# A change to a kernel

A Trainium2 kernel in raw Bass. Each change is traced through the code before it is run; then its result is given, and at the end why.

## The inputs

From the reference program:

~~~python
kernel_name = 'mk_sandwich_d2_jaxref_r8_529ce3'
~~~

The reference program's inputs, by name, type and shape:

~~~text
L0_attn_x: float32 [2, 1024, 128]
L0_attn_w_rms_mix: float32 [128]
L0_attn_w_rms_ffn: float32 [128]
L0_attn_Wg: float32 [128, 128]
L0_attn_bg: float32 [128]
L0_attn_Wv: float32 [128, 128]
L0_attn_bv: float32 [128]
L0_attn_Wd: float32 [128, 128]
L0_attn_bd: float32 [128]
L0_attn_W_gate: float32 [128, 384]
L0_attn_W_up: float32 [128, 384]
L0_attn_W_out: float32 [384, 128]
L0_ffn_Wqkv: float32 [6, 128, 3072]
L0_ffn_q_scale: float32 [6, 64]
L0_ffn_k_scale: float32 [6, 64]
L0_ffn_Wo: float32 [6, 1024, 128]
L0_ffn_ln_g: float32 [6, 128]
L0_ffn_ln_b: float32 [6, 128]
L0_ffn_W1: float32 [6, 128, 682]
L0_ffn_b1: float32 [6, 682]
L0_ffn_W2: float32 [6, 341, 128]
L0_ffn_b2: float32 [6, 128]
L1_attn_W_qkv: float32 [384, 128]
L1_attn_W_out: float32 [128, 128]
L1_ffn_gate_w: float32 [128, 8]
L1_ffn_Wg: float32 [8, 128, 256]
L1_ffn_Wu: float32 [8, 128, 256]
L1_ffn_Wd: float32 [8, 256, 128]
~~~

## The kernel

This version passes the check below. Parts that the changes do not touch are left out, as marked.

~~~python
import concourse.bass as bass
import numpy as np
from concourse import mybir
from contextlib import ExitStack
F32 = mybir.dt.float32
BF16 = mybir.dt.bfloat16
ALU = mybir.AluOpType
ACT = mybir.ActivationFunctionType
AX = mybir.AxisListType
P = 128
B, S, D = 2, 1024, 128
NT = S // P
HALF = 512
NH = S // HALF
DEPTH, HEADS, DH, WIN = 6, 16, 64, 32
PAIRS = HEADS // 2
CH = 4
CB = NT // CH
KW = WIN + P
# ... lines 20 to 22 left out
NE, EI, TOPK = 8, 256, 128
# ... lines 24 to 27 left out
class Flow:
    def __init__(self, ctx, nc, name):
        self.sem = ctx.enter_context(nc.semaphore(name))
        self.used = 0
    def take(self, n=1):
        self.used += n
        return self.used
    def peek(self, n):
        return self.used + n
    def settle(self, eng):
        if self.used:
            eng.sem_inc(self.sem, -self.used)
        self.used = 0
def mixed_layers_kernel(nc, a, out, stages):
    ctx = ExitStack()
    with ctx:
        def sb(name, shape, dt=F32):
            return ctx.enter_context(nc.sbuf_tensor(name, shape, dt))
# ... lines 46 to 48 left out
        XT = sb("XT", [P, B, S])
        XN = sb("XN", [P, S])
        YT = sb("YT", [P, S])
        NTOK = sb("NTOK", [P, NT, D])
        XS = sb("XS", [P, S])
        ident = sb("ident", [P, P])
        identb = sb("identb", [P, P], BF16)
        bandmask = sb("bandmask", [P, 2, 2, 2 * WIN], BF16)
        minus_half = sb("minus_half", [P, 8])
# ... lines 58 to 63 left out
        WQ = sb("WQ", [P, 2, PAIRS * 384])
        WO = sb("WO", [P, PAIRS, D])
# ... lines 66 to 70 left out
        SIN0 = sb("SIN0", [P, NT, 256])
        COSL = sb("COSL", [P, NT, 256])
        SINL = sb("SINL", [P, NT, 256])
        QKT = sb("QKT", [P, 2, WIN + S])
        XB = sb("XB", [P, CH, 512])
        VS = sb("VS", [P, CH, CB, P])
        SQ = sb("SQ", [P, 2, 8, DH])
        N2 = sb("N2", [P, 2, 8])
        N2G = sb("N2G", [P, 2, 8])
        RN = sb("RN", [P, 2, 8])
# ... lines 81 to 93 stand in the diff
        OTS = BIG[:, :].rearrange("p (h s) -> p h s", h=PAIRS)
        PS = ctx.enter_context(nc.psum_tensor("PS", [P, 8, HALF], F32))
        x_loaded, mask_loaded, stage_a_loaded, tables_loaded, s_out = (
            ctx.enter_context(nc.semaphore(n)) for n in
            ("x_loaded", "mask_loaded", "stage_a_loaded", "tables_loaded", "out_written"))
        def bank_tiles(bank, t):
            return PS[:, bank + t // 4, (t % 4) * P:(t % 4 + 1) * P]
        made = flow("constants_made")
        W3 = BIG[:, 0:3 * D].rearrange("p (k n) -> p k n", k=3)
        WGA = BIG[:, 384:384 + FA]
        WUA = BIG[:, 768:768 + FA]
        WOA = BIG[:, 1152:1152 + FA].rearrange("p (j n) -> p j n", j=3)
        PA = BIG[:, 1536:1541]
        bandmask_f32 = BIG[:, 7168:7168 + 3 * KW].rearrange("p (m k) -> p m k", m=3)
        with nc.Block() as block:
# ... lines 109 to 121 left out
            def _(act):
                act.wait_ge(mask_loaded, 16)
                for g in range(4):
                    rows, keys = slice(WIN * g, WIN * g + WIN), slice(WIN * g, WIN * g + 2 * WIN)
                    tiles = bandmask[rows, :, :, :].rearrange("p v t k -> p (v t) k")
                    nc.scalar.activation(tiles[:, 0, :], bandmask_f32[rows, 0, keys], ACT.Copy)
                    nc.scalar.activation(tiles[:, 1:4, :], bandmask_f32[rows, 1, keys].unsqueeze(1)
                                         .to_broadcast([WIN, 3, 2 * WIN]), ACT.Copy)
            @block.gpsimd
            def _(pool):
                pool.memset(ident[:, :], 0.0).then_inc(made.sem, 1)
                pool.memset(identb[:, :], 0.0).then_inc(made.sem, 1)
                pool.memset(minus_half[:, :], -0.5)
                pool.memset(VS[0:WIN, 0, 0, :], 0.0)
                pool.memset(QKT[:, 1, 0:WIN], 0.0)
# ... lines 137 to 149 left out
        def norm(tokens=None, features=None, rms=False, eps=1e-5, dst=None, scale=None, bias=None,
                 residual=None):
            src = tokens if tokens is not None else (lambda t: bank_tiles(0, t))
            with nc.Block() as block:
# ... lines 154 to 169 left out
                def _(dve):
                    def statistics(tiles):
# ... lines 172 to 179 left out
                        cols = slice(tiles[0], tiles[0] + 4)
                        if rms:
                            nc.vector.tensor_tensor(ms[:, cols], mv[:, cols, 0], mv[:, cols, 0], ALU.mult)\
                                .then_inc(aggr_in.sem, 1)
                            dve.wait_ge(aggr_in.sem, aggr_in.take())
                            nc.vector.scalar_tensor_tensor(ve[:, cols], ms[:, cols], eps, mv[:, cols, 1],
                                                           ALU.add, ALU.add).then_inc(var_in.sem, 1)
                        else:
                            nc.vector.tensor_scalar(ve[:, cols], mv[:, cols, 1], eps, None, ALU.add)\
                                .then_inc(var_in.sem, 1)
                    def normalise(tiles):
                        dve.wait_ge(rstd_in.sem, rstd_in.take())
                        done = ntok_in if dst is not None else res_in
                        for t in tiles:
                            if rms:
                                nc.vector.tensor_scalar(NTOK[:, t, :], src(t), rstd[:, t:t + 1], None,
                                                        ALU.mult).then_inc(done.sem, 1)
                            else:
                                nc.vector.tensor_scalar(NTOK[:, t, :], src(t), mv[:, t, 0:1],
                                                        rstd[:, t:t + 1], ALU.subtract, ALU.mult)\
# ... lines 200 to 204 left out
                    if residual is not None:
                        dve.wait_ge(res_in.sem, res_in.take(NT))
                        nc.vector.tensor_tensor(residual, residual, NTOK[:, :, :], ALU.add)
# ... lines 208 to 218 left out
                def _(act):
                    if dst is not None:
                        for h in range(NH):
                            act.wait_ge(nfeat_in.sem, nfeat_in.take())
                            nc.scalar.activation(dst[:, h * HALF:(h + 1) * HALF], PS[:, 2 + h, :],
                                                 ACT.Identity if bias is not None else ACT.Copy,
# ... lines 225 to 227 left out
        def x_tiles(b):
            return lambda t: X[:, bass.ds(b * NT + t, 1), :].rearrange("p o d -> p (o d)")
        def x_batch(b):
            return X[:, bass.ds(b * NT, NT), :]
        if "A" in stages:
            SIG = BIG[:, 2048:2048 + S]
            TAN = BIG[:, 3072:3072 + S]
            SCA = BIG[:, 4096:4096 + S]
            SCX = BIG[:, 5120:5120 + S]
            X1 = BIG[:, 6144:6144 + S]
            HT = BIG[:, 2048:2048 + 3 * S].rearrange("p (j n) -> p j n", j=3)
            SGA = SQ[:, :, :, :].rearrange("p k a b -> p k (a b)")
            GSA = [r[:, :, :].rearrange("p a b -> p (a b)") for r in (R1, R2)]
# ... lines 241 to 247 left out
            with nc.Fori(0, B) as b:
                norm(tokens=x_tiles(b), dst=XS[:, :])
                norm(features=XS, rms=True, eps=1e-6, dst=XN[:, :], scale=PA[:, 0:1])
                with nc.Block() as block:
# ... lines 252 to 259 left out
                    def _(act):
                        for h in range(NH):
                            cols = slice(h * HALF, (h + 1) * HALF)
# ... lines 263 to 269 left out
                    def _(dve):
                        for h in range(NH):
                            cols = slice(h * HALF, (h + 1) * HALF)
                            dve.wait_ge(gates_act.sem, gates_act.take(2))
                            nc.vector.tensor_tensor(SCX[:, cols], SIG[:, cols], TAN[:, cols], ALU.mult)\
                                .then_inc(scan_in.sem, 1)
                            dve.wait_ge(gates_act.sem, gates_act.take())
                            nc.vector.tensor_scalar(SCA[:, cols], SCA[:, cols], 0.998, 0.001,
                                                    ALU.mult, ALU.add).then_inc(scan_in.sem, 1)
                        dve.wait_ge(scan_in.sem, scan_in.take(4))
                        nc.vector.tensor_tensor_scan(YT[:, :], SCA, SCX, 0.0, ALU.mult, ALU.add)\
                            .then_inc(scan_in.sem, 1)
                        dve.wait_ge(scan_in.sem, scan_in.take())
                        nc.vector.tensor_tensor(X1, YT[:, :], XS[:, :], ALU.add)
# ... lines 284 to 286 left out
                with nc.Block() as block:
                    @block.tensor
                    def _(pe):
                        for h in range(NH):
                            cols = slice(h * HALF, (h + 1) * HALF)
# ... lines 292 to 301 left out
                        for h in range(NH):
                            pe.wait_ge(hidden_in.sem, hidden_in.take(3))
                            for j in range(3):
                                mm = nc.tensor.matmul(PS[:, 4 + h, :], WOA[:, j, :],
                                                      HT[:, j, h * HALF:(h + 1) * HALF],
                                                      start=j == 0, stop=j == 2)
                            mm.then_inc(ffn_in.sem, 1)
# ... lines 309 to 317 left out
                    def _(dve):
                        for i in range(3 * NH):
                            h, j = i // 3, i % 3
                            dve.wait_ge(gates_act.sem, gates_act.take())
                            nc.vector.tensor_tensor(GSA[i % 2], PS[:, 2 * (i % 2), :], SGA[:, i % 2, :],
                                                    ALU.mult).then_inc(silu_in.sem, 1)
                            dve.wait_ge(ups_in.sem, ups_in.take())
                            dve.wait_ge(silu_in.sem, silu_in.take())
                            nc.vector.tensor_tensor(HT[:, j, h * HALF:(h + 1) * HALF], GSA[i % 2],
                                                    PS[:, 2 * (i % 2) + 1, :], ALU.mult)\
                                .then_inc(hidden_in.sem, 1)
                        for h in range(NH):
                            dve.wait_ge(ffn_in.sem, ffn_in.take())
                            nc.vector.tensor_tensor(YT[:, h * HALF:(h + 1) * HALF], PS[:, 4 + h, :],
                                                    X1[:, h * HALF:(h + 1) * HALF], ALU.add)
                        for f in (gates_act, silu_in, ups_in, ffn_in):
                            f.settle(dve)
                norm(features=YT, residual=x_batch(b))
        if "B" in stages:
            XTf = XT[:, :, :].rearrange("p b s -> p (b s)")
            WQf = WQ[:, :, :].rearrange("p k n -> p (k n)")
            BIGf = BIG[:, :]
# ... lines 340 to 349 stand in the diff
            layer_in = flow("layer_weights_in")
            proj_in = flow("qkv_in_psum")
            rot_in = flow("rotation_products_ready")
            sq_in = flow("squares_ready")
            pq_free = flow("qkv_banks_read")
            n2_in = flow("square_norms_ready")
            n2g_in = flow("square_norms_guarded")
            rr_in = flow("rotated_and_rnorm_ready")
            qk_in = flow("rotated_scaled_ready")
            qkt_ps = flow("qk_transposed_in_psum")
# ... lines 360 to 362 left out
            p_in = flow("probabilities_ready")
            ro_in = flow("softmax_sums_inverted")
            pn_in = flow("probabilities_normalised")
# ... lines 366 to 370 left out
            o_ps = flow("attention_out_in_psum")
            o_free = flow("attention_out_copied")
# ... lines 373 to 383 left out
            with nc.Block() as block:
                @block.vector
                def _(dve):
                    for shifted in (XS, YT):
                        nc.vector.memset(shifted[D // 2:P, 0:1], 0.0)
            def shift_tokens(b):
                with nc.Block() as block:
                    @block.vector
                    def _(dve):
                        nc.vector.tensor_copy(XS[0:D // 2, :], XTf[0:D // 2, bass.ds(b * S, S)])
                    @block.scalar
                    def _(act):
                        nc.scalar.activation(XS[D // 2:P, 1:S], XTf[D // 2:P, bass.ds(b * S, S - 1)],
                                             ACT.Copy)
            N = PAIRS * CH
            def run(eng, step, flows):
# ... lines 400 to 413 stand in the diff
                par = (l % 2) * (PAIRS * 384)
                upcoming = (l * B + b + 1) // B % LAYERS
                def window_start(c, g, t):
                    return CB * P * c + P * (g // 2) + 2 * WIN * t + WIN * (g % 2)
                def projection_columns(n, i, first):
                    return bass.ds(par + (n // CH + i) * 384 + first, 256 if first == 0 else 128)
                with nc.Block() as block:
                    @block.sync
                    def _(sp):
                        load_scales(sp, upcoming)
                        def step(n, i):
                            if 0 <= n + 1 < N:
                                c = (n + 1) % CH
                                sp.wait_ge(v_in.sem, v_in.take())
                                sp.dma_start(VS[WIN:P, c, :, :], VX[0:P - WIN, c, :, :])\
                                    .then_inc(vs_dma.sem, 16)
                                if c == 0:
                                    sp.dma_start(VS[0:WIN, 0, 1, :], VX[P - WIN:P, 0, 0, :])\
                                        .then_inc(vs_dma.sem, 16)
                                else:
                                    o = (c - 1) * 512 + P
                                    before = XBf[P - WIN:P, o:o + 768].rearrange("p (j n) -> p j n", j=2)
                                    sp.dma_start(VS[0:WIN, c, :, :], before[:, :, 0:P])\
                                        .then_inc(vs_dma.sem, 16)
                                sp.wait_ge(vs_dma.sem, vs_dma.take(32))
                                sp.sem_inc(vs_in.sem, 1)
                        run(sp, step, [v_in, vs_dma])()
                    @block.tensor
                    def _(pe):
                        def step(n, i):
                            values, probs = 0 <= n + 1 < N, 0 <= n - 2 < N
                            if 0 <= n < N:
                                pe.wait_ge(qk_in.sem, qk_in.take())
                                for k in range(2):
                                    for j in range(CB):
                                        tr = nc.tensor.transpose(TQ[:, (2 * k + j) * P:(2 * k + j + 1) * P],
                                                                 QK[:, n % 2, j, k, :], ident[:, :])
# ... lines 451 to 456 stand in the diff
                                        PB[:, n % 2, 2 * h:2 * h + 2, :].rearrange("p t k -> p (t k)"),
                                        ident[:, :])
                            if values:
                                c = (n + 1) % CH
                                for j in range(CB):
                                    t0 = (CB * c + j) * P
                                    last = nc.tensor.matmul(PX[:, j * P:(j + 1) * P], XS[:, t0:t0 + P],
                                                            WQf[:, projection_columns(n + 1, i, 256)],
# ... lines 465 to 483 stand in the diff
                                for h in range(2):
                                    nc.tensor.matmul(
                                        SC[:, h, 0:P], identb[:, :],
                                        bandmask[:, 0 if c == 0 else 1, :, :].rearrange("p t k -> p (t k)"),
                                        start=True, stop=False)
                                for t in range(2):
                                    for g in range(4):
                                        for h in range(2):
                                            rows = slice(DH * h, DH * h + DH)
                                            t0 = window_start(c, g, t)
                                            mm = nc.tensor.matmul(
                                                SC[WIN * g:WIN * g + WIN, h, DH * t:DH * t + DH],
                                                QKT[rows, 0, WIN + t0:2 * WIN + t0],
# ... lines 497 to 502 stand in the diff
                                pe.sem_inc(v_in.sem, 1)
                            if probs:
                                c = (n - 2) % CH
                                if n - 2 > 0:
                                    pe.wait_ge(o_free.sem, o_free.take())
                                for g in range(4):
                                    for t in range(2):
                                        for h in range(2):
                                            keys = slice(2 * WIN * t, 2 * WIN * t + 2 * WIN)
                                            vals = VX if g % 2 else VS
                                            mm = nc.tensor.matmul(
                                                PO[DH * h:DH * h + DH, t, WIN * g:WIN * g + WIN],
                                                vals[keys, c, g // 2, DH * h:DH * h + DH],
                                                XB[keys, (n + 1) % CH, 256 + P * h + WIN * g:
                                                   256 + P * h + WIN * g + WIN],
                                                start=True, stop=True)
                                mm.then_inc(o_ps.sem, 1)
                        settle = run(pe, step, [qk_in, vs_in, pq_free, pn_in, qkt_in, vp_in, o_free])
                        pe.wait_ge(pq_free.sem, pq_free.take(2))
                        pe.wait_ge(o_free.sem, o_free.take())
                        settle()
                    @block.scalar
# ... lines 525 to 530 stand in the diff
                                nc.scalar.activation(
                                    QKT[:, :, WIN + c * CB * P:WIN + (c + 1) * CB * P],
                                    TQ.rearrange("p (k s) -> p k s", k=2), ACT.Copy).then_inc(qkt_in.sem, 1)
                            if values or probs:
                                cols = slice(0 if values else 256, 512 if probs else 256)
# ... lines 536 to 545 stand in the diff
                                    for t in range(2):
                                        u = 2 * h + t
# ... lines 548 to 617 stand in the diff
            GU = [PS[:, 6:8, :], PS[:, 0:2, :]]
            def feed_forward(b):
                with nc.Block() as block:
                    def tokens_of(h):
                        return [(t, PS[:, 2 + h, (t % 4) * P:(t % 4 + 1) * P])
                                for t in range(4 * h, 4 * h + 4)]
                    @block.tensor
                    def _(pe):
                        def project(h, heads):
                            for hp in heads:
                                mm = nc.tensor.matmul(PS[:, h, :], WO[:, hp, :],
                                                      OTS[:, hp, h * HALF:(h + 1) * HALF],
                                                      start=hp == 0, stop=hp == PAIRS - 1)
                            if hp == PAIRS - 1:
                                mm.then_inc(wo_in.sem, 1)
# ... lines 633 to 643 left out
                        def gate_and_up(i):
                            h, j = i // 3, i % 3
                            cols, w = slice(h * HALF, (h + 1) * HALF), FJ[j]
# ... lines 647 to 651 left out
                            nc.tensor.matmul(GU[i % 2][0:w, 0, :], W1[:, FI + j * P:FI + j * P + w],
                                             XN[:, cols], start=True, stop=True).then_inc(proj_in.sem, 1)
                            nc.tensor.matmul(GU[i % 2][0:w, 1, :], W1[:, j * P:j * P + w],
                                             XN[:, cols], start=True, stop=True).then_inc(sc_in.sem, 1)
                        def down(h):
                            pe.wait_ge(gelu_free.sem, gelu_free.take(3))
                            for j, w in enumerate(FJ):
                                mm = nc.tensor.matmul(PS[:, 2 + h, :], W2[0:w, j, :],
                                                      HB[0:w, j, h * HALF:(h + 1) * HALF],
                                                      start=j == 0, stop=j == 2)
                            mm.then_inc(wo_in.sem, 1)
# ... lines 663 to 681 left out
                    def _(act):
                        def shift(h):
                            act.wait_ge(x_in.sem, x_in.take())
                            first = 1 if h == 0 else 0
                            nc.scalar.activation(
                                YT[D // 2:P, h * HALF + first:(h + 1) * HALF],
                                XTf[D // 2:P, bass.ds(b * S + h * HALF - 1 + first, HALF - first)],
                                ACT.Copy).then_inc(shift_in.sem, 1)
# ... lines 690 to 694 left out
                        def gelu(i):
                            w, j = FJ[i % 3], i % 3
                            act.wait_ge(proj_in.sem, proj_in.take())
                            nc.scalar.activation(GL[i % 2][0:w, :], GU[i % 2][0:w, 0, :], ACT.Gelu,
                                                 bias=PL[0:w, 5 + j:6 + j]).then_inc(nmx_in.sem, 1)
                        nc.scalar.activation(XS[D // 2:P, 1:S], XTf[D // 2:P, bass.ds((b + 1) % B * S, S - 1)],
                                             ACT.Copy)
# ... lines 702 to 710 left out
                        for f in (x_in, nfeat_in, proj_in):
                            f.settle(act)
                    @block.vector
                    def _(dve):
                        def residual(h):
                            dve.wait_ge(wo_in.sem, wo_in.take())
                            cols = bass.ds(b * S + h * HALF, HALF)
                            nc.vector.tensor_tensor(XTf[:, cols], XTf[:, cols], PS[:, h, :], ALU.add)\
                                .then_inc(x_in_dve.sem, 1)
                            dve.wait_ge(x_in_dve.sem, x_in_dve.take())
                            dve.sem_inc(x_in.sem, 1)
                            nc.vector.tensor_copy(YT[0:D // 2, h * HALF:(h + 1) * HALF],
                                                  XTf[0:D // 2, cols]).then_inc(shift_in.sem, 1)
                        def statistics(h):
# ... lines 725 to 731 left out
                            nc.vector.tensor_scalar(ve[:, 4 * h:4 * h + 4], mv[:, 4 * h:4 * h + 4, 1],
                                                    1e-5, None, ALU.add).then_inc(var_in.sem, 1)
# ... lines 734 to 771 left out
                    def _(pool):
                        for h in range(NH):
                            pool.wait_ge(var_in.sem, var_in.take())
                            nc.gpsimd.tensor_tensor(rstd[:, 4 * h:4 * h + 4], ve[:, 4 * h:4 * h + 4],
                                                    minus_half[:, 0:4], ALU.pow).then_inc(rstd_in.sem, 1)
# ... lines 777 to 788 left out
            with nc.Block() as block:
                @block.sync
                def _(sp):
                    load_scales(sp, 0)
                    sp.wait_ge(tables_loaded, 3 * 16)
                    sp.sem_inc(table_in.sem, 1)
                    sp.sem_inc(wq_in.sem, 16)
                    sp.sem_inc(layer_in.sem, SMALL_LOADS)
# ... lines 797 to 836 left out
        if "C" in stages:
            WC = BIG[:, 0:384]
# ... lines 839 to 855 left out
            VM = [r[:, :, :].rearrange("p a b -> p (a b)").rearrange("p (j n) -> p j n", n=P)
# ... lines 857 to 902 left out
            with nc.Fori(0, B) as b:
                norm(tokens=x_tiles(b), dst=XN[:, :])
                with nc.Block() as block:
                    @block.tensor
                    def _(pe):
                        for h in range(NH):
                            mm = nc.tensor.matmul(PS[:, h, :], WC[:, 256:384], XN[:, h * HALF:(h + 1) * HALF],
                                                  start=True, stop=True)
                        mm.then_inc(k_ps.sem, 1)
# ... lines 912 to 946 left out
                    def _(dve):
# ... lines 948 to 962 left out
                        nc.vector.tensor_tensor_scan(ZR, ONES, KE, 0.0, ALU.mult, ALU.add).then_inc(z_in.sem, 1)
# ... lines 964 to 967 left out
                        nc.vector.reciprocal(qr, qsum).then_inc(qs_in.sem, 1)
# ... lines 969 to 977 left out
                        nc.vector.tensor_scalar(XS[:, :], ZR, 1e-9, None, ALU.add).then_inc(z_in.sem, 1)
                        dve.wait_ge(z_in.sem, z_in.take())
                        nc.vector.reciprocal(ZR, XS[:, :]).then_inc(z_in.sem, 1)
# ... lines 981 to 988 left out
                with nc.Block() as block:
                    @block.tensor
                    def _(pe):
                        for t in range(NT + 1):
# ... lines 993 to 995 left out
                            for pair in range(2):
                                if 0 <= t - 1 < NT:
                                    pe.wait_ge(a_in.sem, a_in.take())
                                if t < NT:
                                    for g in (2 * pair, 2 * pair + 1):
                                        mm = nc.tensor.matmul(
# ... lines 1002 to 1004 left out
                                    mm.then_inc(a_ps.sem, 1)
                            if 0 <= t - 1 < NT:
# ... lines 1007 to 1011 left out
                                for j in range(4):
                                    for g in range(4):
                                        rows = slice(32 * g, 32 * g + 32)
                                        mm = nc.tensor.matmul(PS[rows, 5, 0:P], VM[(t - 1) % 2][:, j, rows],
# ... lines 1016 to 1018 left out
                                mm.then_inc(oc_ps.sem, 1)
# ... lines 1020 to 1033 left out
                    def _(dve):
# ... lines 1035 to 1043 left out
                        for t in range(NT):
                            for pair in range(2):
                                g = slice(2 * pair, 2 * pair + 2)
                                dve.wait_ge(a_ps.sem, a_ps.take())
                                if pair == 1 and t + 2 < NT:
                                    dve.sem_inc(qm_used.sem, 1)
# ... lines 1050 to 1066 left out
                    def _(act):
# ... lines 1068 to 1077 left out
                        for t in range(NT + 1):
# ... lines 1079 to 1081 left out
                            if t > 0:
                                act.wait_ge(oc_ps.sem, oc_ps.take())
                                if t + 1 < NT:
                                    act.sem_inc(vm_used.sem, 1)
# ... lines 1086 to 1093 left out
                    def _(pool):
                        for t in range(NT):
                            if t > 1:
                                pool.wait_ge(vm_used.sem, vm_used.take())
                            nc.gpsimd.tensor_tensor(VM[t % 2],
                                                    QV[:, t:t + 1, P:2 * P].to_broadcast([P, 4, P]), CMASK,
                                                    ALU.mult).then_inc(vm_in.sem, 1)
                        vm_used.settle(pool)
                norm(features=YT, residual=x_batch(b))
        if "D" in stages:
            WGU = BIG[:, 0:NE * 2 * EI]
            WD = BIG[:, 4096:4096 + NE * 2 * D]
            GW = BIG[:, 6144:6144 + NE]
# ... lines 1107 to 1120 left out
            ONEHOT_T = COSL[:, 4:8, :].rearrange("p a b -> p (a b)")
# ... lines 1122 to 1125 left out
            SGD, GSD, HD, HTD = SQ[:, 0, 0:4, :].rearrange("p a b -> p (a b)"), R1[:, 0, :], \
# ... lines 1127 to 1168 left out
            with nc.Fori(0, B) as b:
                norm(tokens=x_tiles(b), dst=XN[:, :])
                with nc.Block() as block:
                    @block.tensor
                    def _(pe):
                        for t in range(NT):
                            mm = nc.tensor.matmul(PS[:, 0, NE * t:NE * t + NE], XN[:, t * P:(t + 1) * P], GW,
                                                  start=True, stop=True)
                        mm.then_inc(lg_ps.sem, 1)
# ... lines 1178 to 1184 left out
                    def _(dve):
# ... lines 1186 to 1194 left out
                        nc.vector.tensor_reduce(ve[:, :], LE, AX.X, ALU.add).then_inc(lg_in.sem, 1)
                        dve.wait_ge(lg_in.sem, lg_in.take())
                        nc.vector.reciprocal(rstd[:, :], ve[:, :]).then_inc(lg_in.sem, 1)
# ... lines 1198 to 1202 left out
            with nc.Block() as block:
# ... lines 1204 to 1220 left out
                def _(dve):
# ... lines 1222 to 1239 left out
                    nc.vector.tensor_tensor(RK, AT, SEL, ALU.mult).then_inc(rk_in.sem, 1)
# ... lines 1241 to 1245 left out
            with nc.Fori(0, B) as b:
# ... lines 1247 to 1270 left out
                with nc.Block() as block:
                    @block.tensor
                    def _(pe):
                        def step(n, i):
                            now, coming = 0 <= n, 0 <= n + 1 < NE
                            if coming:
                                pe.wait_ge(hot_in.sem, hot_in.take())
                                for t in range(NT):
                                    mm = nc.tensor.matmul(
                                        PS[:, 2, 0:D + NE], ONEHOT[:, t, :], TOK[:, t, :],
                                        start=t == 0, stop=t == NT - 1)
                                mm.then_inc(ch_ps.sem, 1)
# ... lines 1283 to 1290 left out
                            if coming:
                                which = identb[0:B * NE, bass.ds(b * NE + expert(n + 1, i), 1)]
                                for h in range(NH):
                                    mm = nc.tensor.matmul(PS[:, h, :], which.to_broadcast([B * NE, P]),
                                                          RKB[:, h * HALF:(h + 1) * HALF],
                                                          start=True, stop=True)
                                mm.then_inc(place_ps.sem, 1)
# ... lines 1298 to 1301 left out
                            if now:
                                pe.wait_ge(ht_in.sem, ht_in.take())
                                for k in range(2):
                                    mm = nc.tensor.matmul(PS[:, 5, 0:D], HTD[:, k * P:(k + 1) * P],
                                                          WD[:, bass.ds((expert(n, i) * 2 + k) * D, D)],
                                                          start=k == 0, stop=k == 1)
                                mm.then_inc(dn_ps.sem, 1)
# ... lines 1309 to 1313 left out
                            if now:
                                pe.wait_ge(oe_in.sem, oe_in.take())
                                for t in range(NT):
                                    mm = nc.tensor.matmul(bank_tiles(6, t), ONEHOT_T[:, t * P:(t + 1) * P],
                                                          OE, start=False, stop=False,
                                                          skip_group_check=True)
                                mm.then_inc(hott_used.sem, 1)
# ... lines 1321 to 1328 left out
                    def _(act):
                        def step(n, i):
# ... lines 1331 to 1334 left out
                            if coming:
                                act.wait_ge(ch_ps.sem, ch_ps.take())
                                act.sem_inc(hot_used.sem, 1)
                                nc.scalar.activation(CHOSEN[(n + 1) % 2], PS[:, 2, 0:D + NE], ACT.Copy)\
                                    .then_inc(ch_in.sem, 1)
                            if now:
                                act.wait_ge(ht_ps.sem, ht_ps.take())
                                nc.scalar.activation(HTD, PS[:, 5, 0:EI], ACT.Copy).then_inc(ht_in.sem, 1)
# ... lines 1343 to 1346 left out
                            if now:
                                act.wait_ge(dn_ps.sem, dn_ps.take())
                                nc.scalar.activation(OE, PS[:, 5, 0:D], ACT.Copy).then_inc(oe_in.sem, 1)
                        run(act, step, [up_ps, ch_ps, ht_ps, cht_ps, dn_ps])
                    @block.vector
                    def _(dve):
                        def step(n, i):
                            if 0 <= n:
# ... lines 1355 to 1358 left out
                                nc.vector.scalar_tensor_tensor(HD, PS[:, 4, EI:2 * EI],
                                                               CHOSEN[n % 2][:, bass.ds(D + expert(n, i), 1)],
                                                               GSD,
                                                               ALU.mult, ALU.mult).then_inc(hd_in.sem, 1)
# ... lines 1363 to 1375 left out
                        dve.sem_inc(hott_used.sem, 1)
# ... lines 1377 to 1461 left out
~~~

## The check

Each version is built for the chip and then run in the instruction-level simulator with its race detector on. The run must end, and the outputs must be finite and agree with the reference within bounds. A version can fail by a data race, a semaphore race, a deadlock, NaN or inf, wrong values, a read of memory that it has not written, or a refusal by the build. The simulator fills memory that was never written with NaN and refuses most reads of bytes that still belong to an earlier tile.

## Change 1, to the kernel above

~~~diff
--- before.py
+++ after.py
@@ -81,13 +81,10 @@
         R1 = sb("R1", [P, CB, 256])
         R2 = sb("R2", [P, CB, 256])
         RR = sb("RR", [P, CB, 256])
-        R1B = sb("R1B", [P, CB, 256])
-        R2B = sb("R2B", [P, CB, 256])
-        RRB = sb("RRB", [P, CB, 256])
         QK = sb("QK", [P, 2, CB, 2, P])
         NMX = sb("NMX", [P, 4])
         PB = sb("PB", [P, 2, 4, 2 * WIN])
-        PSUMS = sb("PSUMS", [P, 4])
+        PSUMS = sb("PSUMS", [P, 2, 4])
         RO = sb("RO", [P, 4])
         RKB = sb("RKB", [B * NE, S], BF16)
         BIG = sb("BIG", [P, PAIRS * S])
@@ -340,10 +337,9 @@
             XBf = XB[:, :, :].rearrange("p c n -> p (c n)")
             VX = XB[:, :, 0:256].rearrange("p c (j n) -> p c j n", j=CB)
             COSLb = COSL[:, :, :]
-            R1k, R2k, RRk = (R1, R1B), (R2, R2B), (RR, RRB)
-            R2s = [r[:, :, :].rearrange("p j (g v d) -> p j g v d", v=2, d=DH // 2) for r in R2k]
+            R2s = R2[:, :, :].rearrange("p j (g v d) -> p j g v d", v=2, d=DH // 2)
             SINs = SINL[:, :, :].rearrange("p t (g v d) -> p t g v d", v=2, d=DH // 2)
-            RRg = [r[:, :, :].rearrange("p j (g d) -> p (j g) d", d=DH) for r in RRk]
+            RRg = RR[:, :, :].rearrange("p j (g d) -> p (j g) d", d=DH)
             QKg = [QK[:, k, :, :, :].rearrange("p j k (h d) -> p (j k h) d", d=DH) for k in range(2)]
             PQ, TQ, SC, PX, PO = PS[:, 0:2, :], PS[:, 2, :], PS[:, 3:5, :], PS[:, 5, :], PS[:, 6:8, :]
             wq_in = flow("next_wqkv_in")
@@ -400,14 +396,14 @@
                 def settle():
                     for f in flows:
                         f.settle(eng)
-                for n in range(-3, 2):
+                for n in range(-3, 3):
                     step(n, 0)
                 settle()
                 with eng.Fori(0, PAIRS - 2) as i:
-                    for n in range(2, 2 + CH):
+                    for n in range(3, 3 + CH):
                         step(n, i)
                     settle()
-                for n in range(N + 2 - 2 * CH, N + 2):
+                for n in range(N + 3 - 2 * CH, N + 3):
                     step(n, 0)
                 return settle
             def attention(l, b):
@@ -451,6 +447,7 @@
                                 tr.then_inc(qkt_ps.sem, 1)
                             if probs:
                                 pe.wait_ge(vs_in.sem, vs_in.take())
+                                pe.wait_ge(pn_in.sem, pn_in.take())
                                 for h in range(2):
                                     last = nc.tensor.transpose(
                                         PX[:, 256 + h * P:256 + (h + 1) * P],
@@ -465,19 +462,6 @@
                                                             start=True, stop=True)
                             if values or probs:
                                 last.then_inc(vp_ps.sem, 1)
-                            if 0 <= n + 3 < N:
-                                c = (n + 3) % CH
-                                if n + 3 > 1:
-                                    pe.wait_ge(pq_free.sem, pq_free.take())
-                                for j in range(CB):
-                                    t0 = (CB * c + j) * P
-                                    mm = nc.tensor.matmul(PQ[:, (n + 3) % 2, j * 256:(j + 1) * 256],
-                                                          XS[:, t0:t0 + P],
-                                                          WQf[:, projection_columns(n + 3, i, 0)],
-                                                          start=True, stop=True)
-                                mm.then_inc(proj_in.sem, 1)
-                            if 0 <= n - 1 < N:
-                                pe.wait_ge(pn_in.sem, pn_in.take())
                             if 0 <= n < N:
                                 c = n % CH
                                 pe.wait_ge(qkt_in.sem, qkt_in.take())
@@ -497,6 +481,17 @@
                                                 QKT[rows, 1, t0:t0 + 2 * WIN],
                                                 start=False, stop=t == 1)
                                 mm.then_inc(sc_in.sem, 1)
+                            if 0 <= n + 3 < N:
+                                c = (n + 3) % CH
+                                if n + 3 > 1:
+                                    pe.wait_ge(pq_free.sem, pq_free.take())
+                                for j in range(CB):
+                                    t0 = (CB * c + j) * P
+                                    mm = nc.tensor.matmul(PQ[:, (n + 3) % 2, j * 256:(j + 1) * 256],
+                                                          XS[:, t0:t0 + P],
+                                                          WQf[:, projection_columns(n + 3, i, 0)],
+                                                          start=True, stop=True)
+                                mm.then_inc(proj_in.sem, 1)
                             if values or probs:
                                 pe.wait_ge(vp_in.sem, vp_in.take())
                             if values:
@@ -525,6 +520,10 @@
                     def _(act):
                         def step(n, i):
                             values, probs = 0 <= n + 1 < N, 0 <= n - 2 < N
+                            if 0 <= n + 2 < N:
+                                act.wait_ge(proj_in.sem, proj_in.take())
+                                nc.scalar.activation(SQ[:, n % 2, :, :].rearrange("p g d -> p (g d)"),
+                                                     PQ[:, n % 2, :], ACT.Square).then_inc(sq_in.sem, 1)
                             if 0 <= n < N:
                                 c = n % CH
                                 act.wait_ge(qkt_ps.sem, qkt_ps.take())
@@ -536,10 +535,14 @@
                                 act.wait_ge(vp_ps.sem, vp_ps.take())
                                 nc.scalar.activation(XB[:, (n + 1) % CH, cols], PX[:, cols], ACT.Copy)\
                                     .then_inc(vp_in.sem, 1)
-                            if 0 <= n + 3 < N:
-                                act.wait_ge(proj_in.sem, proj_in.take())
-                                nc.scalar.activation(SQ[:, (n + 3) % 2, :, :].rearrange("p g d -> p (g d)"),
-                                                     PQ[:, (n + 3) % 2, :], ACT.Square).then_inc(sq_in.sem, 1)
+                            if 0 <= n - 3 < N:
+                                c = (n - 3) % CH
+                                act.wait_ge(o_ps.sem, o_ps.take())
+                                out = BIGf[:, bass.ds(((n - 3) // CH + i) * S + c * CB * P, CB * P)]
+                                nc.scalar.activation(
+                                    out.rearrange("p (j t q) -> p t j q", j=CB, t=2),
+                                    PO[:, :, 0:P].rearrange("p t (j q) -> p t j q", j=CB), ACT.Copy)\
+                                    .then_inc(o_free.sem, 1)
                             if 0 <= n < N:
                                 act.wait_ge(nmx_in.sem, nmx_in.take())
                                 for h in range(2):
@@ -548,70 +551,60 @@
                                         ex = nc.scalar.activation(PB[:, n % 2, u, :],
                                                                   SC[:, h, DH * t:DH * t + DH], ACT.Exp,
                                                                   bias=NMX[:, u:u + 1],
-                                                                  accum_out=PSUMS[:, u:u + 1])
+                                                                  accum_out=PSUMS[:, n % 2, u:u + 1])
                                 ex.then_inc(p_in.sem, 1)
-                            if probs:
-                                c = (n - 2) % CH
-                                act.wait_ge(o_ps.sem, o_ps.take())
-                                out = BIGf[:, bass.ds(((n - 2) // CH + i) * S + c * CB * P, CB * P)]
-                                nc.scalar.activation(
-                                    out.rearrange("p (j t q) -> p t j q", j=CB, t=2),
-                                    PO[:, :, 0:P].rearrange("p t (j q) -> p t j q", j=CB), ACT.Copy)\
-                                    .then_inc(o_free.sem, 1)
                         run(act, step, [qkt_ps, vp_ps, proj_in, nmx_in, o_ps])()
                     @block.vector
                     def _(dve):
                         def step(n, i):
+                            if 0 <= n < N:
+                                dve.wait_ge(rr_in.sem, rr_in.take())
+                                nc.vector.tensor_tensor(QKg[n % 2], RRg, RN[:, n % 2, :].unsqueeze(2)
+                                                        .to_broadcast([P, 8, DH]), ALU.mult)\
+                                    .then_inc(qk_in.sem, 1)
+                            if 0 <= n + 1 < N:
+                                c = (n + 1) % CH
+                                t = slice(CB * c, CB * c + CB)
+                                qk = PQ[:, (n + 1) % 2, :].rearrange("p (j n) -> p j n", j=CB)
+                                qk5 = qk.rearrange("p j (g v d) -> p j g v d", v=2, d=DH // 2)
+                                nc.vector.tensor_tensor(R1[:, :, :], qk, COSLb[:, t, :], ALU.mult)
+                                for v in range(2):
+                                    rot = nc.vector.tensor_tensor(R2s[:, :, :, v, :],
+                                                                  qk5[:, :, :, 1 - v, :],
+                                                                  SINs[:, t, :, v, :], ALU.mult)
+                                rot.then_inc(rot_in.sem, 1)
                             if 0 <= n + 2 < N:
                                 dve.wait_ge(sq_in.sem, sq_in.take())
                                 nc.vector.tensor_reduce(N2[:, n % 2, :], SQ[:, n % 2, :, :], AX.X, ALU.add)\
                                     .then_inc(n2_in.sem, 1)
-                            if 0 <= n - 1 < N:
-                                dve.wait_ge(p_in.sem, p_in.take())
-                                nc.vector.reciprocal(RO[:, :], PSUMS[:, :]).then_inc(ro_in.sem, 1)
-                                dve.wait_ge(ro_in.sem, ro_in.take())
-                                nc.vector.tensor_tensor(
-                                    PB[:, (n - 1) % 2, :, :], PB[:, (n - 1) % 2, :, :],
-                                    RO[:, :].unsqueeze(2).to_broadcast([P, 4, 2 * WIN]), ALU.mult)\
-                                    .then_inc(pn_in.sem, 1)
-                            if 0 <= n + 2 < N:
-                                c = (n + 2) % CH
-                                t = slice(CB * c, CB * c + CB)
-                                qk = PQ[:, n % 2, :].rearrange("p (j n) -> p j n", j=CB)
-                                qk5 = qk.rearrange("p j (g v d) -> p j g v d", v=2, d=DH // 2)
-                                nc.vector.tensor_tensor(R1k[n % 2][:, :, :], qk, COSLb[:, t, :], ALU.mult)
-                                for v in range(2):
-                                    rot = nc.vector.tensor_tensor(R2s[n % 2][:, :, :, v, :],
-                                                                  qk5[:, :, :, 1 - v, :],
-                                                                  SINs[:, t, :, v, :], ALU.mult)
-                                rot.then_inc(rot_in.sem, 1)
                             if 0 <= n < N:
                                 dve.wait_ge(sc_in.sem, sc_in.take())
                                 nc.vector.tensor_reduce(
                                     NMX[:, :].rearrange("p (h t) -> p h t", h=2),
                                     SC[:, :, 0:P].rearrange("p h (t k) -> p h t k", t=2),
                                     AX.X, ALU.max, negate=True).then_inc(nmx_in.sem, 1)
-                            if 0 <= n + 1 < N:
-                                dve.wait_ge(rr_in.sem, rr_in.take())
-                                nc.vector.tensor_tensor(QKg[(n + 1) % 2], RRg[(n + 1) % 2],
-                                                        RN[:, (n + 1) % 2, :].unsqueeze(2)
-                                                        .to_broadcast([P, 8, DH]), ALU.mult)\
-                                    .then_inc(qk_in.sem, 1)
+                            if 0 <= n - 1 < N:
+                                k = (n - 1) % 2
+                                dve.wait_ge(p_in.sem, p_in.take())
+                                nc.vector.reciprocal(RO[:, :], PSUMS[:, k, :]).then_inc(ro_in.sem, 1)
+                                dve.wait_ge(ro_in.sem, ro_in.take())
+                                nc.vector.tensor_tensor(
+                                    PB[:, k, :, :], PB[:, k, :, :],
+                                    RO[:, :].unsqueeze(2).to_broadcast([P, 4, 2 * WIN]), ALU.mult)\
+                                    .then_inc(pn_in.sem, 1)
                         run(dve, step, [sq_in, p_in, ro_in, sc_in, rr_in])()
                     @block.gpsimd
                     def _(pool):
                         def step(n, i):
+                            if 0 <= n + 1 < N:
+                                pool.wait_ge(rot_in.sem, rot_in.take())
+                                pool.sem_inc(pq_free.sem, 1)
+                                nc.gpsimd.tensor_tensor(RR[:, :, :], R1[:, :, :], R2[:, :, :], ALU.add)\
+                                    .then_inc(rr_in.sem, 1)
                             if 0 <= n + 2 < N:
                                 pool.wait_ge(n2_in.sem, n2_in.take())
-                                nc.gpsimd.tensor_scalar(N2G[:, n % 2, :], N2[:, n % 2, :], 1e-24, None, ALU.max)\
-                                    .then_inc(n2g_in.sem, 1)
-                                pool.wait_ge(n2g_in.sem, n2g_in.take())
-                                nc.gpsimd.tensor_tensor(RN[:, n % 2, :], N2G[:, n % 2, :], minus_half[:, :], ALU.pow)
-                                pool.wait_ge(rot_in.sem, rot_in.take())
-                                pool.sem_inc(pq_free.sem, 1)
-                                nc.gpsimd.tensor_tensor(RRk[n % 2][:, :, :], R1k[n % 2][:, :, :],
-                                                        R2k[n % 2][:, :, :], ALU.add)\
-                                    .then_inc(rr_in.sem, 1)
+                                nc.gpsimd.tensor_scalar(RN[:, n % 2, :], N2[:, n % 2, :], 1e-24, -0.5,
+                                                        ALU.max, ALU.pow)
                         run(pool, step, [n2_in, n2g_in, rot_in])()
             GL = [BIG[:, k * HALF:(k + 1) * HALF] for k in range(2)]
             HB = BIG[:, 2 * HALF:2 * HALF + 3 * S].rearrange("p (j s) -> p j s", j=3)
~~~

### Trace

1. The diff, in order.
 - Buffers: R1B, R2B and RRB go; PSUMS becomes [P, 2, 4]. The views R2s and RRg become single.
 - `run`: prologue n = -3..2, loop n = 3..6 for i in 0..5, tail N+3-2*CH..N+2.
 - PE: the `pn_in` wait moves from the n-1 guard to the `probs` guard; projection n+3 moves behind the scores.
 - ACT: Square of tile n+2 moves to the head of the step, on PQ/SQ[n%2]; the PO copy handles tile n-3, ahead of Exp; accum_out goes to PSUMS[n%2].
 - DVE: the order becomes QK n, rotation n+1, reduce n+2, max n, normalise n-1.
 - Pool: add n+1 comes first, then one fused max/pow into RN for n+2.

2. Loop bounds, with N = 32. The prologue covers -3..2; the loop covers 3..6 plus 4i, so 3..26; the tail covers 27..34. No tile is skipped. In the loop `(n - 3)//CH + i` gives i for n = 3..6, and projection index (n+3)//CH gives 1 at n=3,4 and 2 at n=5,6, which is right with i added. At n=26 the tile n+3 is 29, below 32, so the compile-time guards hold. PO copies run at n = 3..34, which is 32 of them.

3. Counts.
 - `pn_in`: 32 increments (n-1 = 0..31), 32 waits (n-2 = 0..31).
 - `o_free`: 32 increments; waits for tiles 1..31, plus the closing one.
 - `pq_free`: 32 increments; waits for tiles 2..31 are 30, plus take(2).
 - `rr_in`, `sq_in`, `proj_in`, `sc_in`: 32 each side.
 - n2g_in stays in the Pool flow list with used 0, so `if self.used` skips it.
 Counts balance, and each settle subtracts only what its waiter consumed.

4. Does the start deadlock? PE -3 projects tile 0, PE -2 tile 1. ACT -2 squares tile 0; DVE -2 reduces it; Pool -2 makes RN 0. DVE -1 rotates tile 0 without waiting; Pool -1 gives pq_free 1 and rr 0. PE -1 then projects tile 2. Step 0: DVE multiplies QK 0, rotates 1, reduces 2 (ACT 0 squares tile 2 from PE -1), then waits for sc_in 0. PE 0 transposes, ACT copies TQ, PE scores. Nothing cyclic.

5. A middle and the last trip. PE n waits for pn of n-2, made at the end of DVE n-1, which needs Exp n-2 of ACT n-2. PE's projection n+3 needs rotation n+1, which precedes DVE's max wait. ACT n's PO copy waits on o_ps of n-3 from PE n-1; PE n's PO waits on that copy, whose earlier needs in ACT n (vp_ps, qkt_ps) PE has already issued. At n=33 PE handles tile 31 with pn 31 from DVE 32; ACT 34 copies it out, and PE's closing `o_free` wait is met.

6. Does rotation read PQ before it is projected? Rotation n+1 has no wait on projection, but DVE waited on sq_in for n+1 at step n-1, and that Square followed proj_in. Tile n+3 overwrites the bank after pq_free for n+1, given after the rotation, and the rotation follows sq_in of the same tile, so both readers have finished. ACT and DVE reads of one bank are also separated by sq_in.

7. Can single R1 and R2 be overwritten while Pool reads them? DVE n first does `dve.wait_ge(rr_in.sem, rr_in.take())` for tile n, the completion of Pool's add n. Only then does it write R1 for n+1. RR: Pool's add n+1 waits on rot_in for n+1, issued on DVE behind the QK n multiply that reads RR. The Trainium skill states that the VectorE queue is strict FIFO, and the rotation's completion is taken as following that multiply's, as the passing code takes a single rot_in for three writes.

8. RN. Pool writes RN for tile n at step n-2, then add n at step n-1 increments rr_in. Each Q7 core serves its own 16 partitions and works through its share in order, so rr_in n covers RN n. The overwrite of RN[n%2] with n+2 waits on n2_in, whose reduce is behind the QK n multiply on DVE. N2[n%2] is rewritten two steps later, after rr_in n+2, behind Pool's earlier RN read. Fusion removes the N2G same-engine read-after-write; operands are SBUF, and max then pow of at least 1e-24 gives at most 1e12, finite. Both ops were already used on Pool. The Trainium skill does not say that this pair is disallowed in one tensor_scalar.

9. SQ. ACT n writes SQ[n%2] for tile n+2 at the head. Proj n+2 required pq_free for n, so rotation n, so reduce n at DVE n-2 has read the slot. Closed.

10. The old PE wait for pn of n-1 also kept scores n off SC until Exp n-1 had read it. Is SC now overwritten early? Scores n wait for `qkt_in`, incremented by ACT's TQ copy at step n. Exp n-1 is the last work of ACT n-1, ahead of that copy on the same strict FIFO queue. So banks 3 and 4 are free when qkt_in n arrives. DVE's max n-1 ended before nmx_in let Exp n-1 run.

11. NMX has one slot, and max n now precedes the wait for p_in n-1. Does it overwrite a bias in use? Max n waits for sc_in n, which follows qkt_in n, which follows Exp n-1 on ACT. The same chain closes it.

12. PB and PSUMS. Exp n writes slot n%2 after ACT's vp_ps wait in step n; that semaphore rides a PE instruction behind the PB n-2 transposes, which waited for pn n-2. Hence reciprocal and multiply of n-2 are done. Without the second PSUMS slot Exp n could meet reciprocal n-1; `PSUMS[:, k, :]` with k=(n-1)%2 separates them. RO is written then read across ro_in.

13. QK, TQ, PX, XB. QK[n%2] for n follows sc_in n-1, past transposes n-2. TQ n follows qkt_in n-1 on PE. PX n follows vp_in n-1. The XB copy of step n follows vp_ps n, behind PO n-1's reads; MATMULs complete in program order. PO banks wait on o_free.

14. Removed names. R1B, R2B, RRB have no printed use left, GSA uses (R1, R2), and the deciding line of VM's source list is left out. SBUF only shrinks.

15. Forecast: no fault is met on the printed lines. The riskiest access is scores n writing SC, together with max n writing NMX, without the p_in or pn_in wait of n-1. The line that closes both is `pe.wait_ge(qkt_in.sem, qkt_in.take())`, through ACT's FIFO order. Left as doubts are a hidden use of a removed name and the builder's view of the fused Pool instruction.

Verdict before the run: it passes the check (chance of passing: 83 in 100).

### Result

The version was refused by the build.

~~~text
AssertionError: tensor_scalar on nc.gpsimd: op0=max and op1=pow must each be one of bypass, add, subtract, mult, max, min, is_equal, is_gt, is_ge, is_le, is_lt, the Pool engine's TENSOR_SCALAR op set (neuron-cc: NCC_IXCG966 "Instruction engine check failed (Pool)"; a bit-vector op pair is a Vector-engine-only form there, NCC_IBIR766). not_equal and the bit-vector ops run on nc.vector.tensor_scalar; divide, pow, mod and abs_max on neither engine's tensor_scalar
  line 596, in attention: @block.gpsimd
  line 608, in _: run(pool, step, [n2_in, n2g_in, rot_in])()
  line 400, in run: step(n, 0)
  line 606, in step: nc.gpsimd.tensor_scalar(RN[:, n % 2, :], N2[:, n % 2, :], 1e-24, -0.5,
~~~

## Trying a fix

Step 8 meets the fused Pool instruction but accepts it, since both ops were already used on Pool. The message refuses `op0=max and op1=pow`: `max` is in Pool's TENSOR_SCALAR set, while `pow` is on neither engine's `tensor_scalar`. In the passing code `pow` stood in a `nc.gpsimd.tensor_tensor` with `minus_half` as its second tensor. The change folded it into `nc.gpsimd.tensor_scalar(RN[:, n % 2, :], N2[:, n % 2, :], 1e-24, -0.5,` and the build stops at the first step that reaches this line. A repair has to keep the clamp at 1e-24 and raise the result to -0.5 in an accepted form. VectorE would not help, because the message excludes `pow` there too. `N2G`, `minus_half` and `n2g_in` all still exist, so the clamp can go to `N2G`, with a wait before the `tensor_tensor` pow. No other printed `tensor_scalar` uses `pow`.

~~~diff
--- before.py
+++ after.py
@@ -604,6 +604,8 @@
                             if 0 <= n + 2 < N:
                                 pool.wait_ge(n2_in.sem, n2_in.take())
-                                nc.gpsimd.tensor_scalar(RN[:, n % 2, :], N2[:, n % 2, :], 1e-24, -0.5,
-                                                        ALU.max, ALU.pow)
+                                nc.gpsimd.tensor_scalar(N2G[:, n % 2, :], N2[:, n % 2, :], 1e-24, None, ALU.max)\
+                                    .then_inc(n2g_in.sem, 1)
+                                pool.wait_ge(n2g_in.sem, n2g_in.take())
+                                nc.gpsimd.tensor_tensor(RN[:, n % 2, :], N2G[:, n % 2, :], minus_half[:, :], ALU.pow)
                         run(pool, step, [n2_in, n2g_in, rot_in])()
             GL = [BIG[:, k * HALF:(k + 1) * HALF] for k in range(2)]
~~~

Both instructions are forms the passing kernel already built, and RN for tile n+2 is still written before the add whose `rr_in` releases its reader. `n2g_in` gets 32 increments and 32 waits, and it is still in Pool's flow list, so it settles. SBUF gains nothing. The refusal may have hidden a later fault: the new schedule has never run, and a left-out line might still name `R1B` or `R2B`. The counts and chains above hold, so a pass is expected. Chance of passing: 86 in 100.

The patched version failed with a data race.

~~~text
RaceCondition: Single-core race (core 0)
WRITE(RO) without proper synchronization with prior op READ(RO) which is DVE instruction #569, but this WRITE is only synchronized with DVE instructions through #568.
Prior Instruction I-2270 : DVE TensorTensor wait:S[softmax_sums_inverted]>=5 out=[dt.float32@PB_set:[[512, 128], [1, 256]]] in=[dt.float32@PB_set:[[512, 128], [1, 256]], dt.float32@RO_set:[[4, 128], [1, 4], [0, 64]]] op=AluOpType.mult  update:S[probabilities_normalised]++1
Current Instruction I-2272 : DVE Reciprocal wait:S[probabilities_ready]>=6 out=[dt.float32@RO_set:[[4, 128], [1, 4]]] in=[dt.float32@PSUMS_set+4:[[8, 128], [1, 4]]]  update:S[softmax_sums_inverted]++1
~~~

### A second try, on top of the first

The first fault is gone: the build accepts the split Pool pair, and a race it hid now shows. The Reciprocal writing RO waits `probabilities_ready>=6`, but the TensorTensor behind `softmax_sums_inverted>=5` may still read RO. The tail starts at n=27, normalising tile 26, so these are tiles 31 and 30. In the passing code PE waited `pn_in` for 30 before scores 31, so `p_in` 31 covered that multiply. The change moved that wait behind `probs`, so PE 31 waits only for tile 29. Up to step 31, DVE's own `sc_in` wait in the step supplies the cover; step 32 has no scores, so RO's one slot is open. A repair must separate neighbouring tiles. Two alternating buffers do this and keep the late `pn_in` wait; keeping `RO` itself as [P, 4] spares any left-out use of its shape.

~~~diff
--- before.py
+++ after.py
@@ -87,4 +87,6 @@
         PSUMS = sb("PSUMS", [P, 2, 4])
         RO = sb("RO", [P, 4])
+        ROB = sb("ROB", [P, 4])
+        ROk = (RO, ROB)
         RKB = sb("RKB", [B * NE, S], BF16)
         BIG = sb("BIG", [P, PAIRS * S])
@@ -587,9 +589,9 @@
                                 k = (n - 1) % 2
                                 dve.wait_ge(p_in.sem, p_in.take())
-                                nc.vector.reciprocal(RO[:, :], PSUMS[:, k, :]).then_inc(ro_in.sem, 1)
+                                nc.vector.reciprocal(ROk[k][:, :], PSUMS[:, k, :]).then_inc(ro_in.sem, 1)
                                 dve.wait_ge(ro_in.sem, ro_in.take())
                                 nc.vector.tensor_tensor(
                                     PB[:, k, :, :], PB[:, k, :, :],
-                                    RO[:, :].unsqueeze(2).to_broadcast([P, 4, 2 * WIN]), ALU.mult)\
+                                    ROk[k][:, :].unsqueeze(2).to_broadcast([P, 4, 2 * WIN]), ALU.mult)\
                                     .then_inc(pn_in.sem, 1)
                         run(dve, step, [sq_in, p_in, ro_in, sc_in, rr_in])()
~~~

Reciprocal m now has to follow only multiply m-2. PE waits `pn_in` for m-2 before the transposes behind `vp_ps`, ACT takes `vp_ps` before Exp m, and `p_in` m follows, in the tail too. No count changes, and the added 16 bytes per partition are far below what R1B, R2B and RRB freed. The reported pair sits at the last tile of a tail, so the loop was largely exercised; a later stage naming a removed buffer would have failed the build already. Chance of passing: 88 in 100.

The patched version passed the check.

The pass confirms that the check accepts the split Pool pair and the two alternating RO buffers. The patch cures both faults for the check and adds no wait beyond `n2g_in`; it gives up the fused Pool instruction. The first try's "The counts and chains above hold" was false as to the chains: step 12 never ordered RO's next write. The patched version was not run on a chip, and no printed line shows another place to mend.

## Why change 1 failed

Each op of a fused instruction has to be legal for the instruction that carries it on that engine; the rule comes from the builder's message. The earlier kernel was protected because its exponent lay in a tile and went through a `tensor_tensor`.

The second fault falls under another rule: a compute instruction that only writes a single-slot buffer, like the Reciprocal here, may rewrite it only after its last reader is known to have finished. A wait on `ro_in` orders the write of RO before the read, and says nothing of that read before the next write. RO had been kept safe by a PE wait placed before the scores, and also by DVE's normalise n-1 standing ahead of max n, whose `nmx_in` Exp n waits for; the change took away both. The moved wait protected it only as long as new scores followed, and the drain step after the last scores had none.

On a chip. The build refuses this version, so no program exists and nothing reaches a chip.

The trace in hindsight. Step 8 went wrong. It said "Both ops were already used on Pool", which took legality from two different instructions. In the printed code every Pool pow is a `tensor_tensor` against a `minus_half` tile, also in `rstd[:, 4 * h:4 * h + 4], ve[:, 4 * h:4 * h + 4]`. A tile filled only to serve as an exponent suggested that an immediate exponent was not available; the allowed set itself is not printed before the message. Step 15 did name "the builder's view of the fused Pool instruction" as a doubt.

Step 12 was incomplete: "RO is written then read across ro_in" covers the read after the write and leaves out the next write. Steps 10 and 11 asked what replaced the moved `pn_in` wait for SC and DVE's `p_in` wait, now behind the max, for NMX. The same question for RO, put at step 32, where no scores are left, would have found the race that the first try uncovered.

Step 5 says PE n's wait on pn of n-2 is met by DVE n-1, which agrees with the code.

To carry over. When a change fuses two instructions into one, check each op against the instruction that now carries it on that engine; that the engine ran pow in `tensor_tensor` does not show that its `tensor_scalar` takes pow. When a wait moves, list every single-slot buffer it protected and check the last steps of the pipeline too, where other waits drop out.
